# A change to a kernel

A Trainium2 kernel in raw Bass for eight cores. Each change is traced through the code before it is run; then its result is given, and at the end why.

## The inputs

From the reference program:

~~~python
kernel_name = 'mk_seq_postln_d2_jaxref_1024_09e852'
~~~

The reference program's inputs, by name, type and shape, before any split over the cores:

~~~text
L0_attn_x: float32 [8, 2048, 1024]
L0_attn_wq: float32 [1024, 256]
L0_attn_bq: float32 [256]
L0_attn_wqc: float32 [256, 896]
L0_attn_bqc: float32 [896]
L0_attn_wqr: float32 [1024, 128]
L0_attn_bqr: float32 [128]
L0_attn_wkv: float32 [1024, 256]
L0_attn_bkv: float32 [256]
L0_attn_wkr: float32 [1024, 128]
L0_attn_bkr: float32 [128]
L0_attn_wkc: float32 [256, 896]
L0_attn_bkc: float32 [896]
L0_attn_wv: float32 [256, 1024]
L0_attn_bv: float32 [1024]
L0_attn_wo: float32 [1024, 1024]
L0_attn_bo: float32 [1024]
L0_ffn_Wg: float32 [1024, 32]
L0_ffn_W1: float32 [32, 1024, 512]
L0_ffn_W2: float32 [32, 512, 1024]
L0_ffn_W3: float32 [32, 1024, 512]
L0_ffn_Ws1: float32 [1024, 1024]
L0_ffn_Ws2: float32 [1024, 1024]
L0_ffn_Ws3: float32 [1024, 1024]
L1_attn_wq: float32 [64, 1024]
L1_attn_wk: float32 [64, 1024]
L1_attn_wv: float32 [64, 1024]
L1_attn_wo: float32 [1024, 64]
L1_ffn_w_gate: int32 [3072, 1024]
L1_ffn_w_up: int32 [3072, 1024]
L1_ffn_w_down: int32 [1024, 3072]
~~~

## The kernel

This version passes the check below. Parts that the changes do not touch are left out, as marked.

~~~python
import math
import numpy as np
import ml_dtypes
import concourse.bass as bass
import concourse.mybir as mybir
from concourse.bass import IndirectOffsetOnAxis
from concourse.bass_utils import run_bass_kernel_spmd
F32 = mybir.dt.float32
BF16 = mybir.dt.bfloat16
I32 = mybir.dt.int32
U32 = mybir.dt.uint32
U8 = mybir.dt.uint8
AF = mybir.ActivationFunctionType
ALU = mybir.AluOpType
AX = mybir.AxisListType
# ... lines 16 to 26 left out
FIRST = [0]
for _c, _dd in UNITS:
    FIRST.append(FIRST[-1] + 4 * (_c + 1))
NSTEP = FIRST[-1]
STEP = []
for _u, (_c, _dd) in enumerate(UNITS):
    for _kb in range(4 * (_c + 1)):
        STEP.append((_u, _c, _dd, _kb))
MASKED = [0]
for _u, _c, _dd, _kb in STEP:
    MASKED.append(MASKED[-1] + (_kb >= 4 * _c))
NE = 5
PAIR_LAST = {FIRST[8 * _c + 8] // 2 - 1: _c for _c in range(NCH)}
SUMMED = [0]
for _p in range(NSTEP // 2):
    SUMMED.append(SUMMED[-1] + (_p not in PAIR_LAST))
SH0, SH1, FF0, NPASS = 0, 33, 34, 40
# ... lines 44 to 49 left out
SWI = [(SH0, c) for c in range(NCH)] + [(1 + e, None) for e in range(EXP)] \
# ... lines 51 to 55 left out
def source(p):
    if p in (SH0, SH1):
# ... lines 58 to 61 left out
def loads(p):
    if source(p)[0] in ("sh", "direct"):
        return [("wd", p, i) for i in range(6)]
    return [("wl", p)]
# ... lines 66 to 73 left out
def outproj_items(tt):
    out = []
    for hf in range(2):
        out += [([("op", tt, hf, i)], i == 3) for i in range(4)]
        out[-1][0].append(("oe", tt, hf))
    return out
def router_items(tt):
    return [([("tp", tt, 0, 0)], False), ([("tp", tt, 0, 1), ("te", tt, 0)], True),
            ([("tp", tt, 1, 0)], False), ([("tp", tt, 1, 1), ("te", tt, 1)], True),
            ([("rt", tt, 0), ("xt", tt)], False), ([("rt", tt, 1), ("rl", tt)], True),
            ([("rm", tt), ("re", tt)], True)]
def norm_one(c):
    ta, tb, tc, td = [4 * c + i for i in range(4)]
    op = {tt: outproj_items(tt) for tt in (ta, tb, tc, td)}
    rt = {tt: router_items(tt) for tt in (ta, tb, tc, td)}
    for i in range(3):
        op[tc][i][0].append(("L1", ta, i))
        rt[ta][2 * i][0].append(("L1", tc, i))
    op[tc][5][0].append(("L2", ta))
    op[tc][6][0].append(("L3", ta))
    op[td][2][0].append(("L2", tb))
    op[td][4][0].append(("L3", tb))
# ... lines 96 to 108 stand in the diff
    def put(g, *items):
        fixed.setdefault(g, []).extend(items)
    put(12, *[("N", 3, 0, h) for h in range(2)], ("NQ", 3))
    put(14, *[("N", 3, 1, h) for h in range(2)])
    put(15, ("NM", 3))
    put(3, ("B", 2))
    put(18, ("lwo",))
# ... lines 116 to 126 stand in the diff
    for c in range(NCH):
        e = FIRST[8 * c + 8]
        put(e + 2, ("SE", c), ("EV", 8 * c + 7))
        if c < 3:
            for i in range(4):
                put(e + 3 + i, ("RQ", c, i))
            put(e + 7, ("HL", c))
    queue, held, spread, credit = [], False, [], 0.0
    for g in range(NSTEP + 3):
        if g < NSTEP:
            seq.append(("S", g))
        if g >= 3:
            seq.append(("X", g - 3))
            if g % 2 == 0:
# ... lines 141 to 147 stand in the diff
            it = spread.pop(0)
            seq += [it, ("NO",) + it[1:]]
            if not spread:
                queue += norm_one(it[1])
        elif queue and (credit >= 1.0 or spread):
            items, closed = queue.pop(0)
            credit -= 1.0
            seq += items
            held = not closed
    for items, closed in queue:
        seq += items
def tail_steps(seq):
    def flat(slots):
        return [it for items, closed in slots for it in items]
    def gu(c, m):
        return [("gu", SH0, c, m)]
    def up(c, m):
        return [("up", SH0, c, m)]
    def dn(c, m):
        return [("dn", SH0, c, 2 * m), ("dn", SH0, c, 2 * m + 1)]
    def rows(tt):
        return [("tp", tt, 0, 0), ("tp", tt, 0, 1), ("te", tt, 0), ("tp", tt, 1, 0), ("tp", tt, 1, 1), ("te", tt, 1),
                ("xt", tt)]
    def logits(tt):
        return [("rt", tt, 0), ("rt", tt, 1), ("rl", tt)]
    def fold(tt):
        return [("rm", tt), ("re", tt)]
# ... lines 175 to 202 stand in the diff
def expert_steps(seq):
    late = loads(AFTER[0])
    for e in range(EXP):
        for m in range(4):
            seq.append(("eg", e, m))
            if e and m < 3:
                seq += [("ed", e - 1, 2 * m), ("ed", e - 1, 2 * m + 1), ("sc", 3 * (e - 1) + m)]
            if e + 1 < EXP and m < 3:
                b = 3 * (e + 1) + m
                seq.append(("tr", b))
                if b + NXG < NBLK:
                    seq.append(("gt", b + NXG))
            if e and m == 2:
                late += loads(AFTER[e]) if e in AFTER and AFTER[e] < FF0 else []
                if e == 27:
                    seq += [("lx2", c) for c in range(3)]
            take = 1 + m % 2
            seq += late[:take]
            late = late[take:]
    return late
def combine_steps(seq, late):
    for c in range(NCH):
        for m in range(4):
            seq.append(("gu", SH1, c, m))
# ... lines 227 to 231 left out
            else:
# ... lines 233 to 235 left out
                if (c, m) == (1, 1):
                    seq += late + loads(AFTER[31])
                if (c, m) == (2, 0):
                    seq += loads(AFTER[32])
    for tt in range(12, 16):
        combine_tile(seq, tt)
    seq += loads(AFTER[SH1])
    seq += [("Q", 0), ("M2b", 15), ("t2", 14), ("kv", 13), ("kv", 14), ("t2", 15), ("Q", 1), ("My", 15),
            ("kv", 15), ("en",), ("Q", 2), ("LM", 0), ("LM", 1), ("Q", 3)]
def combine_tile(seq, tt):
    for hf in range(2):
        seq.append(("dc", tt, hf))
        n = 2 * tt + hf + NYR
        if n < 32:
            seq.append(("yl", n))
    seq.append(("M2a", tt))
    if tt >= 1:
        seq.append(("M2b", tt - 1))
    if tt >= 2:
        seq.append(("t2", tt - 2))
    if tt >= 3:
        seq.append(("kv", tt - 3))
def last_steps(seq):
# ... lines 259 to 267 left out
    for i, (p, c) in enumerate(FFN_UNITS):
        for m in range(4):
            seq.append(("gu", p, c, m))
            tt = 4 * c + 4 + m
            if p == FF0 and c < 3:
                if m >= 2:
                    seq.append(("t3", tt - 2))
                seq += out(tt)
                if m:
                    seq.append(("N2b", tt - 1))
            if p == FF0 + 1 and c < 3:
                seq += [[("N2b", 4 * c + 7), ("t3", 4 * c + 6)], [("t3", 4 * c + 7)], [], []][m]
            if i:
                q, b = FFN_UNITS[i - 1]
                seq += [("dn", q, b, 2 * m), ("dn", q, b, 2 * m + 1)]
                if q == NPASS - 1:
                    seq.append(("Za", 4 * b + m))
                    if 4 * b + m:
                        seq.append(("Zb", 4 * b + m - 1))
                if m == 3 and b == 3 and q in AFTER:
                    seq += loads(AFTER[q])
    for t in range(4):
        seq += [("dn", NPASS - 1, 3, 2 * t), ("dn", NPASS - 1, 3, 2 * t + 1), ("Za", 12 + t), ("Zb", 11 + t)]
    seq.append(("Zb", 15))
def build_sequence():
    seq = []
    for c in range(NCH):
        seq += [("A", c, m) for m in (4, 5)] + [("RP", c, nm) for nm in "qk"] \
            + [("A", c, m) for m in range(4)] + [("G7", c)] + ([("B", c - 2)] if c >= 2 else [])
        if c + 2 < NCH:
            seq.append(("lx", c + 2))
        if c == 1:
            seq += [("cast", 0), ("cast", 1)]
        for j in range(8):
            seq.append(("V", c, j))
            if c and j % 2:
                seq.append(("N", c - 1, j // 4, j // 2 % 2))
        if c:
            seq += [("NQ", c - 1), ("NM", c - 1)]
        for i in range(14):
            seq.append(("C", c, i))
# ... lines 309 to 316 left out
class SelfSem:
# ... lines 318 to 321 left out
    def mark(self, instr):
        self.n += 1
        return instr.then_inc(self.handle, 1)
    def wait(self):
        self.eng.wait_ge(self.handle, self.n)
class Kern:
    def __init__(self):
# ... lines 329 to 351 left out
        din("diagsel", [128, 8]); din("ones", [128, 128])
# ... lines 353 to 374 left out
        self.diagsel = sb("diagsel_s", [128, 8], F32)
# ... lines 376 to 380 left out
        self.nr = sb("nr", [128, 8], F32)
        self.diag = sb("diag", [128, 8], F32)
        self.mhalf = sb("mhalf", [128, 1], F32)
# ... lines 384 to 402 left out
    def memory(self):
# ... lines 404 to 426 left out
        self.hot = [f(190464 + 1024 * i, 256).rearrange("p (s n) -> p s n", s=2) for i in range(2)]
# ... lines 428 to 467 left out
    def bank(self, slot, n=1):
        b = BANK[slot]
        return self.psum[:, b * 512:(b + n) * 512]
# ... lines 471 to 475 left out
    def use(self, key):
        slot, n = self.filled[key]
        return self["full_" + slot], n, self["free_" + slot], slot
    def stats(self, tt):
        return self.st[:, (tt % 4) * 24:(tt % 4) * 24 + 24]
def pass_end(p):
    if SH0 < p < SH1:
        return ("ed", p - 1, 5)
    return ("dc", 15, 1) if p == SH1 else ("dn", p, 3, 7)
# ... lines 485 to 490 left out
def wait_pass(K, eng, p):
    if BEFORE[p] is not None:
        full, n, free, slot = K.use(pass_end(BEFORE[p]))
# ... lines 494 to 498 left out
        full, n, free, slot = K.use(("op", 15, 1))
        eng.wait_ge(full, n)
    elif p == 3:
        eng.wait_ge(K["score"], NSTEP)
        full, n, free, slot = K.use(("gu", SH0, 2, 3))
# ... lines 504 to 509 left out
    slot = "b%d" % ((28 * c + order) % 6)
    n, free, full = K.take(slot, ("A", c, m))
# ... lines 512 to 523 left out
        full, n, evacuated, slot = K.use(("A", c, 1))
        t.wait_ge(evacuated, n)
    slot = "b%d" % ((28 * c + 6 + j) % 6)
    n, free, full = K.take(slot, ("V", c, j))
# ... lines 528 to 540 left out
        full, n, evacuated, slot = K.use(("A", c, 3))
        t.wait_ge(evacuated, n)
    slot = "b%d" % ((28 * c + 14 + i) % 6)
    n, free, full = K.take(slot, ("C", c, i))
# ... lines 545 to 551 left out
def pe_norms(K, t, c, w, h):
    slot = "f7" if c == 3 else fslot(w)
    if h == 0:
        n, free, full = K.take(slot, ("N", c, w))
# ... lines 556 to 565 left out
def pe_bound(K, t, c):
    n, free, full = K.take("f7", ("B", c))
    t.wait_ge(free, n)
    t.wait_ge(K["diag"], c + 1)
    t.matmul(K.bank("f7")[:, 0:8], K.ones, K.diag, start=True, stop=True).then_inc(full, 1)
def pe_score(K, t, g):
    u, c, dd, kb = STEP[g]
# ... lines 573 to 587 left out
    u, c, dd, kb = STEP[g]
# ... lines 589 to 602 left out
    u, c, dd, kb = STEP[2 * pair]
    if dd == 0 and kb == 0:
        n, free, full = K.take("f6", ("SM", c))
# ... lines 606 to 615 left out
def pe_broadcast(K, t, c, dd):
    slot = "f7" if c < 3 else fslot(dd)
    n, free, full = K.take(slot, ("BC", c, dd))
# ... lines 619 to 625 left out
def pe_outproj(K, t, tt, hf, i):
# ... lines 627 to 629 left out
    if r == 0 and hf == 0 and i == 0:
        for dd in (6, 7):
            full, n, normed, slot = K.use(("BC", c, dd))
            t.wait_ge(normed, n)
    slot = filler(tt, hf)
    if i == 0:
        n, free, full = K.take(slot, ("op", tt, hf))
# ... lines 637 to 646 left out
    slot = filler(tt, hf)
    if i == 0:
        n, free, full = K.take(slot, ("tp", tt, hf))
# ... lines 650 to 659 left out
    slot = filler(tt, tt)
    if i == 0:
        n, free, full = K.take(slot, ("rt", tt))
# ... lines 663 to 672 left out
def pe_table(K, t, j):
    c, i = j // 8, j % 8
    slot = filler(4 * c, 1)
    if i == 0:
        n, free, full = K.take(slot, ("tb", c))
        t.wait_ge(free, n)
    t.wait_ge(K["hot"], j + 1)
    for q in range(2):
        mm = t.matmul(K.bank(slot)[:, 0:192], K.hot[j % 2][:, q, :], K.val[j % 2][:, q, :, :],
# ... lines 682 to 684 left out
    slot = filler(tt, tt + 1)
    n, free, full = K.take(slot, ("rm", tt))
# ... lines 687 to 690 left out
def pe_prefix(K, t, c):
    slot = filler(4 * c, 0)
    n, free, full = K.take(slot, ("pf", c))
# ... lines 694 to 704 left out
    full, n, free, slot = K.use(("A", c, m))
# ... lines 706 to 712 left out
    full, n, free, slot = K.use(("C", c, i))
# ... lines 714 to 716 left out
    a.activation(dst, K.bank(slot), AF.Gelu, bias=b[:, m:m + 1]).then_inc(free, 1)
# ... lines 718 to 721 left out
def act_exp(K, a, g):
    u, c, dd, kb = STEP[g]
    a.wait_ge(K["score"], g + 1)
    if dd == 0 and kb == 0:
        full, n, copied, slot = K.use(("B", c))
# ... lines 727 to 736 left out
    a.activation(K.E[g % NE][:, :, 128 * j:512], ps[:, :, 128 * j:512], AF.Exp,
                 bias=K.negmb[:, c * 8 + dd:c * 8 + dd + 1], scale=0.125).then_inc(K["exp"], 1)
def act_route(K, a, c):
    a.wait_ge(K["rsub"], c + 1)
    a.activation(K.sub, K.sub, AF.Exp)
    a.activation(K.t4, K.t4, AF.Exp).then_inc(K["rexp"], 1)
def rsqrt_guess(K, v, own, x, half, r):
    bits = r.bitcast(I32)
    v.tensor_scalar(half, x, -0.5, None, ALU.mult)
    own.mark(v.tensor_scalar(bits, x.bitcast(I32), 1, None, ALU.arith_shift_right))
    own.wait()
    own.mark(v.tensor_scalar(bits, bits, -1.0, RSQRT_MAGIC, ALU.mult, ALU.add))
def rsqrt_steps(K, v, own, n, half, r, a):
    own.wait()
    for _ in range(n):
        own.mark(v.tensor_tensor(a, r, r, ALU.mult))
        own.wait()
        own.mark(v.tensor_tensor(a, a, half, ALU.mult))
# ... lines 755 to 763 stand in the diff
    if c == 0 and nm == "q":
        v.wait_ge(K["bias"], 16 * 4)
    if nm == "q":
        v.wait_ge(K["cs%d" % (c % 2)], 32 * (c // 2 + 1))
    v.wait_ge(full, n)
    if c:
        v.wait_ge(K["g7"], 2 * c)
    ps, sin, r, x = K.bank(slot), K.sin[c % 2], K.rot[nm], K.rope[nm]
    v.scalar_tensor_tensor(r[0:64, :], ps[64:128, :], K.bA[64:128, m:m + 1], sin[64:128, :], ALU.add, ALU.mult)
    v.scalar_tensor_tensor(r[64:128, :], ps[0:64, :], K.bA[0:64, m:m + 1], sin[0:64, :], ALU.add, ALU.mult)
    v.scalar_tensor_tensor(x, ps, K.bA[:, m:m + 1], K.cos[c % 2], ALU.add, ALU.mult).then_inc(free, 1)
    v.wait_ge(free, n)
    v.tensor_tensor(x, x, r, ALU.add).then_inc(K["roped"], 1)
def dve_value(K, v, c, j):
    tt, hf = 4 * c + j // 2, j % 2
    full, n, free, slot = K.use(("V", c, j))
    v.wait_ge(full, n)
    v.tensor_tensor(K.v[:, tt, 4 * hf:4 * hf + 4, :], K.bank(slot).rearrange("p (d n) -> p d n", d=4),
                    K.bv_b[:, hf * 512:(hf + 1) * 512].rearrange("p (d n) -> p d n", d=4),
                    ALU.add).then_inc(free, 1)
def dve_square(K, v, c, dd):
    if dd < 7:
        full, n, free, slot = K.use(("C", c, dd))
        v.wait_ge(free, n)
    else:
        v.wait_ge(K["g7"], 2 * c + 2)
    if c and dd == 0:
        full, n, free, slot = K.use(("N", c - 1, 1))
# ... lines 792 to 824 stand in the diff
    v.tensor_copy(K.negmb[:, c * 8:(c + 1) * 8], K.bank(slot)[:, 0:8]).then_inc(free, 1)
def dve_mask(K, v, g):
    u, c, dd, kb = STEP[g]
    j = kb - 4 * c
    e = K.E[g % NE][:, :, 128 * j:128 * j + 128]
    v.wait_ge(K["exp"], g + 1)
    v.tensor_tensor(e, e, K.tri.rearrange("p (i n) -> p i n", i=1).broadcast_to([128, 2, 128]),
                    ALU.mult).then_inc(K["msk"], 1)
def dve_evac(K, v, u):
    c, dd = UNITS[u]
    v.wait_ge(K["ctx"], FIRST[u + 1])
    if u >= 8:
        full, n, normed, slot = K.use(("BC", c - 1, dd))
        v.wait_ge(normed, n)
    v.tensor_copy(K.cx[:, dd, :], K.bank("d%d" % (4 + u % 2))).then_inc(K["cxe"], 1)
def dve_sums(K, v, c):
    full, n, free, slot = K.use(("SM", c))
    v.wait_ge(full, n)
# ... lines 843 to 850 left out
    v.tensor_tensor(rec[:, a:512], ps[0:64, a:512], rec[:, a:512], ALU.add).then_inc(free, 1)
def dve_recip(K, v, c, i):
    full, n, free, slot = K.use(("SM", c))
# ... lines 854 to 856 left out
def dve_split(K, v, own, c):
    v.wait_ge(K["rcp"], 4 * c + 4)
    if c:
        full, n, free, slot = K.use(("BC", c - 1, 7))
        v.wait_ge(full, n)
    own.mark(v.tensor_copy(K.hl[0:64, :], K.rec[:, :]))
    own.wait()
    v.tensor_tensor(K.hl[64:128, :], K.rec[:, :], K.hl[0:64, :], ALU.subtract).then_inc(K["hl"], 1)
def dve_norm(K, v, c, dd):
    full, n, free, slot = K.use(("BC", c, dd))
    v.wait_ge(full, n)
    v.wait_ge(K["cxe"], 8 * c + dd + 1)
    v.tensor_tensor(K.q[:, c, dd, :], K.cx[:, dd, :], K.bank(slot), ALU.mult).then_inc(free, 1)
def dve_bias(K, v, own):
    own.mark(v.memset(K.bo2, 0.0))
    own.wait()
    v.wait_ge(K["bo"], 16)
    own.mark(v.tensor_copy(K.bo2[0:1, :], K.bo_f))
    own.wait()
    v.tensor_tensor(K.bo2[32:33, :], K.bo_f, K.bo2[0:1, :], ALU.subtract).then_inc(K["bo2"], 1)
def dve_outproj(K, v, tt, hf):
    full, n, free, slot = K.use(("op", tt, hf))
# ... lines 879 to 882 left out
    v.tensor_tensor(y, y, K.bank(slot), ALU.add).then_inc(free, 1)
    v.wait_ge(free, n)
    v.bn_stats(K.stats(tt)[:, 6 * hf:6 * hf + 6], y).then_inc(K["st"], 1)
def dve_norm1_stats(K, v, own, tt, part):
    s = K.st[:, (tt % 4) * 24:(tt % 4) * 24 + 48].rearrange("p (t w) -> p t w", t=2)
    x, half, a, r = (s[:, :, i:i + 1] for i in (14, 15, 16, 17))
    own.wait()
    if part == 0:
# ... lines 891 to 893 left out
        own.mark(op)
        own.wait()
        own.mark(v.tensor_scalar(x, s[:, :, 13:14], LNEPS, None, ALU.add))
        own.wait()
        rsqrt_guess(K, v, own, x, half, r)
    if part == 1:
        rsqrt_steps(K, v, own, 2, half, r, a)
    if part == 2:
        rsqrt_steps(K, v, own, 1, half, r, a)
        own.mark(v.scalar_tensor_tensor(s[:, :, 18:19], s[:, :, 12:13], -1.0, r, ALU.mult, ALU.mult))
def dve_norm1_row(K, v, own, tt):
    s = K.stats(tt)
    own.wait()
    if tt >= 2:
        v.wait_ge(K["xn%d" % (tt % 2)], 16 * (tt // 2))
    v.tensor_scalar(K.xb[tt % 2], K.y[:, tt, :], s[:, 17:18], s[:, 18:19], ALU.mult, ALU.add).then_inc(K["xb1"], 1)
def dve_norm1_y(K, v, own, tt):
# ... lines 911 to 913 left out
    else:
        own.wait()
    y = K.y[:, tt, :]
    v.tensor_scalar(y, y, s[:, 17:18], s[:, 18:19], ALU.mult, ALU.add).then_inc(K["yn1"], 1)
def dve_transpose32(K, v, tt, hf):
    full, n, free, slot = K.use(("tp", tt, hf))
# ... lines 920 to 931 left out
        full, n, free, slot = K.use(("tp", tt, hf))
# ... lines 933 to 936 left out
def act_norm1_row(K, a, tt):
    if tt == 12:
        full, n, copied, slot = K.use(("tb", 2))
# ... lines 940 to 944 left out
    full, n, free, slot = K.use(("tp", tt, 1))
# ... lines 946 to 952 left out
        full, n, free, slot = K.use(("tp", tt, hf))
# ... lines 954 to 956 left out
    full, n, free, slot = K.use(("rt", tt))
# ... lines 958 to 962 left out
def dve_slots(K, v, own, c):
    full, n, free, slot = K.use(("pf", c))
    v.wait_ge(full, n)
    pr = K.bank(slot)[:, 0:128].rearrange("p (t o e) -> p t o e", t=4, o=1)
    v.tensor_tensor(K.tmp.rearrange("p (t r e) -> p t r e", t=4, r=4),
                    K.oh.rearrange("p (t r e) -> p t r e", t=4, r=4),
                    pr.broadcast_to([128, 4, 4, 32]), ALU.mult).then_inc(free, 1)
    v.wait_ge(free, n)
    own.mark(v.reduce_sum(K.pos.rearrange("p (s o) -> p s o", o=1),
                          K.tmp.rearrange("p (s e) -> p s e", s=16), axis=AX.X))
    if c < 3:
        own.mark(v.reduce_sum(K.mtot.rearrange("p (e o) -> p e o", o=1),
                              K.M.rearrange("p (t e) -> p e t", t=4), axis=AX.X))
    v.wait_ge(K["rexp"], c + 1)
    own.mark(v.reduce_sum(K.se.rearrange("p (t o) -> p t o", o=1),
                          K.sub.rearrange("p (t e) -> p t e", t=4), axis=AX.X))
    own.wait()
    if c < 3:
        own.mark(v.tensor_tensor(K.mrun, K.mrun, K.mtot, ALU.add))
    own.mark(v.tensor_scalar(K.jj, K.pos, 128.0, None, ALU.is_ge))
    own.mark(v.reciprocal(K.se, K.se))
    own.wait()
    own.mark(v.scalar_tensor_tensor(K.jj, K.pos, 256.0, K.jj, ALU.is_ge, ALU.add))
    v.tensor_tensor(K.wt.rearrange("p (t r) -> p t r", t=4), K.t4.rearrange("p (t r) -> p t r", t=4),
                    K.se.rearrange("p (t o) -> p t o", o=1).broadcast_to([128, 4, 4]), ALU.mult)
    own.wait()
    v.scalar_tensor_tensor(K.blk, K.ixf, 3.0, K.jj, ALU.mult, ALU.add)
    v.scalar_tensor_tensor(K.lane, K.jj, -128.0, K.pos, ALU.mult, ALU.add).then_inc(K["slot"], 1)
def dve_place(K, v, j):
# ... lines 992 to 999 left out
    v.tensor_tensor(K.hot[j % 2], lane.broadcast_to([128, 2, 128]), one.broadcast_to([128, 2, 128]),
                    ALU.is_equal)
    for q in range(2):
        s = 2 * i + q
        v.tensor_scalar(K.val[j % 2][:, q, 0, :], K.iota[:, 0:NBLK], K.blk[:, s:s + 1],
                        K.number[:, 16 * c + s:16 * c + s + 1], ALU.is_equal, ALU.mult)
        op = v.tensor_scalar(K.val[j % 2][:, q, 1, :], K.iota[:, 0:NBLK], K.blk[:, s:s + 1],
                             K.wt[:, s:s + 1], ALU.is_equal, ALU.mult)
    op.then_inc(K["hot"], 1)
def dve_table(K, v, own, c):
    full, n, free, slot = K.use(("tb", c))
# ... lines 1011 to 1015 left out
    prior, m, added, s = K.use(("tb", c - 1))
    v.wait_ge(added, m)
    v.tensor_tensor(K.tab, K.tab, new, ALU.add).then_inc(free, 1)
# ... lines 1019 to 1022 left out
    own.mark(v.tensor_scalar(empty, K.tab[:, 0, :], 0.0, float(BIG), ALU.is_equal, ALU.mult))
    own.wait()
    own.mark(v.scalar_tensor_tensor(empty, K.tab[:, 0, :], -1.0, empty, ALU.add, ALU.add))
    own.wait()
    own.mark(v.tensor_copy(K.pair, empty))
    own.wait()
    v.tensor_scalar(K.token, K.pair, 2, None, ALU.arith_shift_right).then_inc(K["tabs"], 1)
def dve_logits(K, v, tt):
    full, n, free, slot = K.use(("rm", tt))
    v.wait_ge(full, n)
    v.tensor_copy(K.lgc[:, (tt % 4) * 32:(tt % 4) * 32 + 32], K.bank(slot)[:, 0:32]).then_inc(free, 1)
def dve_choose(K, v, own, c):
    for r in range(4):
        full, n, free, slot = K.use(("rm", 4 * c + r))
# ... lines 1037 to 1039 left out
    own.mark(op)
    own.wait()
# ... lines 1042 to 1046 left out
    own.mark(op)
# ... lines 1048 to 1052 left out
    own.wait()
    own.mark(v.tensor_copy(K.ixf.rearrange("p (t r) -> p t r", t=4),
                           K.ix8.rearrange("p (t e) -> p t e", t=4)[:, :, 0:4]))
    own.wait()
    own.mark(v.tensor_tensor(K.oh.rearrange("p (s e) -> p s e", s=16),
# ... lines 1058 to 1060 left out
    own.wait()
    own.mark(v.reduce_sum(K.tmp[:, 0:128].rearrange("p (t e) -> p t e", t=4),
                          K.oh.rearrange("p (t r e) -> p t e r", t=4, r=4), axis=AX.X))
    own.wait()
    v.tensor_copy(K.M, K.tmp[:, 0:128]).then_inc(K["M"], 1)
def pe_gate_up(K, t, p, c, m):
    s = SET[p]
    if m == 0:
        t.wait_ge(K[LOADED[p][0]], LOADED[p][1])
        if p == SH0:
# ... lines 1071 to 1080 left out
    slot = "p%d" % (m % 2)
    n, free, full = K.take(slot, ("gu", p, c, m))
# ... lines 1083 to 1092 left out
def pe_down(K, t, p, c, j):
    s, hb = SET[p], K.h[HSLOT[p, c]]
    r, hf = j // 2, j % 2
    if j == 0:
        t.wait_ge(K[LOADED[p][3]], LOADED[p][2])
        for m in (2, 3):
            full, n, multiplied, slot = K.use(("gu", p, c, m))
            t.wait_ge(multiplied, n)
    slot = "d%d" % (4 + hf)
    n, free, full = K.take(slot, ("dn", p, c, j))
# ... lines 1103 to 1110 left out
def pe_down_combine(K, t, tt, hf):
    c, r, i = tt // 4, tt % 4, 2 * tt + hf
    s, hb = SET[SH1], K.h[HSLOT[SH1, c]]
    if r == 0 and hf == 0:
        t.wait_ge(K[LOADED[SH1][3]], LOADED[SH1][2])
        for m in (2, 3):
            full, n, multiplied, slot = K.use(("gu", SH1, c, m))
            t.wait_ge(multiplied, n)
    slot = "d%d" % (4 + hf)
    n, free, full = K.take(slot, ("dc", tt, hf))
# ... lines 1121 to 1136 left out
    slot = "p%d" % (m % 2)
    n, free, full = K.take(slot, ("eg", e, m))
# ... lines 1139 to 1154 left out
    slot = "d%d" % (4 + hf)
    n, free, full = K.take(slot, ("ed", e, j))
# ... lines 1157 to 1162 left out
    slot = fslot(b)
    n, free, full = K.take(slot, ("tr", b))
# ... lines 1165 to 1171 left out
    slot = "d%d" % (4 + tt % 2) if norm == 3 and tt < 4 else fslot(tt)
    n, free, full = K.take(slot, ("t%d" % norm, tt))
# ... lines 1174 to 1180 left out
    slot = fslot(tt)
    n, free, full = K.take(slot, ("kv", tt))
# ... lines 1183 to 1192 left out
    slot = "d%d" % (4 + c % 2)
    n, free, full = K.take(slot, ("Q", c))
# ... lines 1195 to 1203 left out
    n, free, full = K.take("p0", ("en",))
# ... lines 1205 to 1213 left out
    slot = fslot(hf)
    n, free, full = K.take(slot, ("LM", hf))
# ... lines 1216 to 1221 left out
    slot = lslot(tt, hf)
    n, free, full = K.take(slot, ("ou", tt, hf))
# ... lines 1224 to 1230 left out
def act_gate(K, a, p, c, m):
    full, n, free, slot = K.use(("gu", p, c, m))
    a.wait_ge(full, n)
    if p == SH0 and c < 2 and m == 0:
# ... lines 1235 to 1239 left out
    full, n, free, slot = K.use(("eg", e, m))
# ... lines 1241 to 1244 left out
    full, n, free, slot = K.use(("tr", b))
# ... lines 1246 to 1252 left out
    full, n, free, slot = K.use(("ed", e, j))
# ... lines 1254 to 1267 left out
    full, n, free, slot = K.use(("t3", tt - 2) if tt >= 2 else ("t2", tt + 14))
# ... lines 1269 to 1277 left out
    full, n, free, slot = K.use(("t%d" % norm, tt))
# ... lines 1279 to 1282 left out
    full, n, free, slot = K.use(("Q", c))
# ... lines 1284 to 1287 left out
    full, n, free, slot = K.use(("LM", 1))
# ... lines 1289 to 1297 left out
def dve_up(K, v, p, c, m):
    full, n, free, slot = K.use(("gu", p, c, m))
    v.wait_ge(K["silu"], silu_count((p, c), m))
    hb = K.h[HSLOT[p, c]][:, m, :]
    v.tensor_tensor(hb, hb, K.bank(slot, 2)[:, 512:1024], ALU.mult).then_inc(free, 1)
def dve_down(K, v, p, c, j):
    full, n, free, slot = K.use(("dn", p, c, j))
    tt, hf = 4 * c + j // 2, j % 2
    y = K.y[:, tt, hf * 512:(hf + 1) * 512]
    if p == SH0:
# ... lines 1308 to 1312 left out
    else:
        f, m, added, s = K.use(("dn", p - 1, c, j))
        v.wait_ge(added, m)
    v.wait_ge(full, n)
    if p >= FF0:
        v.scalar_tensor_tensor(y, K.bank(slot), INVQ * INVQ, y, ALU.mult, ALU.add).then_inc(free, 1)
    else:
        v.tensor_tensor(y, y, K.bank(slot), ALU.add).then_inc(free, 1)
# ... lines 1321 to 1323 left out
def dve_expert_up(K, v, e, m):
    full, n, free, slot = K.use(("eg", e, m))
    v.wait_ge(K["silu"], silu_count((e + 1, None), m))
    hb = K.h[HSLOT[e + 1, None]][:, m, 0:CAP]
    v.tensor_tensor(hb, hb, K.bank(slot, 2)[:, 512:512 + CAP], ALU.mult).then_inc(free, 1)
def dve_expert_down(K, v, e, j):
# ... lines 1330 to 1332 left out
    full, n, free, slot = K.use(("ed", e, j))
# ... lines 1334 to 1340 left out
    v.tensor_scalar(K.og[b % NOG][:, 0:512], K.bank(slot), K.tab[:, 1, b:b + 1], None,
                    ALU.mult).then_inc(free, 1)
def dve_combine(K, v, tt, hf):
    full, n, free, slot = K.use(("dc", tt, hf))
    f, m, added, s = K.use(("dn", SH0, tt // 4, 2 * (tt % 4) + hf))
# ... lines 1346 to 1348 left out
    v.tensor_tensor(y, y, K.bank(slot), ALU.add).then_inc(free, 1)
    v.wait_ge(free, n)
    v.bn_stats(K.stats(tt)[:, 6 * hf:6 * hf + 6], y).then_inc(K["st"], 1)
def dve_linear_out(K, v, tt, hf):
    full, n, free, slot = K.use(("ou", tt, hf))
# ... lines 1354 to 1356 left out
    v.tensor_tensor(y, y, K.bank(slot), ALU.add).then_inc(free, 1)
# ... lines 1358 to 1368 left out
def dve_norm_row(K, v, tt, norm):
# ... lines 1370 to 1373 left out
        full, n, free, slot = K.use(prior)
        v.wait_ge(full, n)
    v.tensor_scalar(K.xb2[tt % 2], K.y[:, tt, :], s[:, 17:18], s[:, 18:19], ALU.mult,
                    ALU.add).then_inc(K["row%d" % norm], 1)
def dve_keyval(K, v, tt):
    full, n, free, slot = K.use(("kv", tt))
# ... lines 1380 to 1382 left out
    full, n, free, slot = K.use(("en",))
# ... lines 1384 to 1386 left out
    full, n, free, slot = K.use(("LM", 0))
    v.wait_ge(full, n)
    v.tensor_copy(K.l1m[:, 0:512], K.bank(slot)[0:64, :]).then_inc(free, 1)
def dve_final(K, v, tt):
# ... lines 1391 to 1393 left out
    v.tensor_scalar(y, y, s[:, 17:18], s[:, 18:19], ALU.mult, ALU.add).then_inc(K["outv"], 1)
def pool_rstd(K, g, own, tt, norm):
# ... lines 1396 to 1409 left out
    own.mark(g.tensor_scalar(s[:, 14:15], s[:, 13:14], LNEPS, None, ALU.add))
    own.wait()
    own.mark(g.tensor_tensor(s[:, 17:18], s[:, 14:15], K.mhalf, ALU.pow))
    own.wait()
    g.tensor_scalar(s[:, 18:19], s[:, 12:13], s[:, 17:18], -1.0, ALU.mult, ALU.mult).then_inc(K["rs"], 1)
def tensor_program(K, t):
    for it in SEQ:
        kind, at = it[0], it[1:]
# ... lines 1418 to 1423 left out
        elif kind == "N":
            pe_norms(K, t, *at)
        elif kind == "B":
# ... lines 1427 to 1429 left out
        elif kind == "X":
# ... lines 1431 to 1433 left out
        elif kind == "BC":
# ... lines 1435 to 1443 left out
        elif kind == "pf":
            pe_prefix(K, t, *at)
        elif kind == "hot":
            pe_table(K, t, *at)
        elif kind == "gu":
            pe_gate_up(K, t, *at)
        elif kind == "dn":
# ... lines 1451 to 1459 left out
        elif kind in ("t2", "t3"):
# ... lines 1461 to 1471 left out
def scalar_program(K, a):
    for it in SEQ:
        kind, at = it[0], it[1:]
# ... lines 1475 to 1482 left out
        elif kind == "RX":
            act_route(K, a, *at)
        elif kind == "L2" and at[0] >= 12:
# ... lines 1486 to 1490 left out
        elif kind == "gu":
# ... lines 1492 to 1502 left out
        elif kind in ("N2b", "Ny"):
            act_norm_y(K, a, at[0], 3)
        elif kind in ("t2", "t3"):
            act_rows_back(K, a, at[0], int(kind[1]))
        elif kind == "Q":
            act_query(K, a, *at)
        elif kind == "LM" and at[0] == 1:
            act_linear_map(K, a)
        elif kind == "Zb":
            act_final(K, a, *at)
def vector_program(K, v):
    own = SelfSem(v, K["dve"])
    v.memset(K.mrun, 0.0)
    for it in SEQ:
        kind, at = it[0], it[1:]
        if kind == "RP":
            dve_rope(K, v, *at)
            if at == (2, "k"):
                dve_bias(K, v, own)
        elif kind == "V":
            dve_value(K, v, *at)
        elif kind == "C" and at[1] < 7:
            dve_square(K, v, *at)
# ... lines 1526 to 1534 stand in the diff
            if STEP[at[0]][3] >= 4 * STEP[at[0]][1]:
                dve_mask(K, v, *at)
        elif kind == "EV":
            dve_evac(K, v, *at)
        elif kind == "SE":
            dve_sums(K, v, *at)
        elif kind == "RQ":
            dve_recip(K, v, *at)
        elif kind == "HL":
            dve_split(K, v, own, *at)
        elif kind == "NO":
            dve_norm(K, v, *at)
        elif kind == "oe":
            dve_outproj(K, v, *at)
        elif kind == "L1":
            dve_norm1_stats(K, v, own, *at)
        elif kind == "L2" and at[0] < 12:
            dve_norm1_row(K, v, own, *at)
        elif kind == "L3":
# ... lines 1554 to 1562 left out
        elif kind == "R2":
            dve_choose(K, v, own, *at)
        elif kind == "R3":
            dve_slots(K, v, own, *at)
        elif kind == "pl":
            dve_place(K, v, *at)
        elif kind == "tb":
            dve_table(K, v, own, *at)
        elif kind == "up" or (kind == "gu" and at[0] != SH0):
            dve_up(K, v, *at)
        elif kind == "dn":
# ... lines 1574 to 1580 left out
        elif kind in ("M2a", "N2a", "Za"):
            dve_aggregate(K, v, at[0], {"M": 2, "N": 3, "Z": 4}[kind[0]])
# ... lines 1583 to 1588 left out
        elif kind == "LM" and at[0] == 0:
            dve_linear_map(K, v)
        elif kind == "ou":
            dve_linear_out(K, v, *at)
        elif kind == "Zb":
            dve_final(K, v, *at)
def pool_input(K, g, c):
    x = K.d["xt"][c].rearrange("p (k n) -> p k n", k=8)
    for i in range(2):
        g.dma_start(K.xt[c % 2][:, 4 * i:4 * i + 4, :],
                    x[:, 4 * i:4 * i + 4, :]).then_inc(K["xt%d_%d" % (c % 2, i)], 16)
def pool_square(K, g, c, dd):
    if dd < 7:
        full, n, free, slot = K.use(("C", c, 7 + dd))
        g.wait_ge(free, n)
    else:
        g.wait_ge(K["g7"], 2 * c + 1)
    if c and dd == 0:
        full, n, free, slot = K.use(("N", c - 1, 0))
# ... lines 1608 to 1616 stand in the diff
    if i == 0:
        g.wait_ge(K["slot"], 4)
        for j in range(2):
            g.wait_ge(K["xn%d" % j], 128)
            g.wait_ge(K["x1s%d" % j], 128)
    if i == 3:
        g.wait_ge(K["tabs"], 1)
    if i == 4:
        full, n, free, slot = K.use(("gu", SH0, 3, 3))
        g.wait_ge(full, n)
    g.memset(K.xg[i], 0.0).then_inc(K["xgz"], 1)
def pool_gather(K, g, b):
    if b == 0:
        for i in range(3):
            pool_clear(K, g, i)
        g.wait_ge(K["tabs"], 1)
    if b in (3, 4, 5):
        pool_clear(K, g, b)
# ... lines 1635 to 1637 left out
        full, n, free, slot = K.use(("tr", b - NXG))
        g.wait_ge(full, n)
    g.indirect_dma_start(K.xg[b % NXG], None, K.xn1, IndirectOffsetOnAxis(K.token[:, b:b + 1], 0),
                         bounds_check=K.edge["rows"], oob_is_err=False).then_inc(K["xg%d" % (b % NXG)], 16)
def pool_scatter(K, g, b):
    for hf in range(2):
        full, n, evacuated, slot = K.use(("ed", b // 3, 2 * (b % 3) + hf))
# ... lines 1645 to 1648 left out
def pool_weights(K, g, p, i):
    s, (kind, w) = SET[p], source(p)
    if p == SH0 and i in (0, 4):
        full, n, free, slot = K.use(("op", 7 if i == 0 else 11, 1))
# ... lines 1653 to 1661 left out
    s, (kind, w) = SET[p], source(p)
# ... lines 1663 to 1672 left out
def gpsimd_program(K, g):
    own = SelfSem(g, K["pool"])
    K.edge = {"rows": g.to_reg(S - 1), "pairs": g.to_reg(4 * S - 1)}
    wA = K.d["wA"]
    for m in (4, 5, 0, 1, 2, 3):
        g.dma_start(K.wA[:, m], wA[m].rearrange("p (k n) -> p k n", k=8)).then_inc(K["wA%d" % m], 16)
        if m == 4:
            pool_input(K, g, 0)
    g.dma_start(K.wv, K.d["wv"].rearrange("p (k n) -> p k n", k=2)).then_inc(K["wv"], 16)
    g.dma_start(K.wc["k"], K.d["wkc"].rearrange("p (k n) -> p k n", k=2)).then_inc(K["wkc"], 16)
    g.dma_start(K.wc["q"], K.d["wqc"].rearrange("p (k n) -> p k n", k=2)).then_inc(K["wqc"], 16)
    pool_input(K, g, 1)
    own.mark(g.memset(K.mhalf, -0.5))
    for it in SEQ:
        kind, at = it[0], it[1:]
        if kind == "lx":
            full, n, free, slot = K.use(("A", at[0] - 2, 3))
            g.wait_ge(full, n)
            pool_input(K, g, at[0])
        elif kind == "C" and at[1] >= 7:
# ... lines 1693 to 1698 stand in the diff
                g.wait_ge(full, n)
            g.dma_start(K.wo, K.d["wo"].rearrange("p (k n) -> p k n", k=8)).then_inc(K["wo"], 16)
        elif kind == "cast":
            pool_cast(K, g, *at)
        elif kind == "gt":
            pool_gather(K, g, *at)
        elif kind == "sc":
            pool_scatter(K, g, *at)
        elif kind == "wd":
            pool_weights(K, g, *at)
        elif kind == "wl" and source(at[0])[0] == "ffn":
            pool_ffn_weights(K, g, *at)
        elif kind == "wl1":
            pool_linear_weights(K, g)
        elif kind in ("M2a", "N2a", "Za"):
            pool_rstd(K, g, own, at[0], {"M": 2, "N": 3, "Z": 4}[kind[0]])
def sync_rope_tables(K, s, c):
    s.dma_start(K.cos[c % 2], K.d["ropecos"][:, c * 512:(c + 1) * 512]).then_inc(K["cs%d" % (c % 2)], 16)
    s.dma_start(K.sin[c % 2], K.d["ropesin"][:, c * 512:(c + 1) * 512]).then_inc(K["cs%d" % (c % 2)], 16)
def sync_constants(K, s):
# ... lines 1719 to 1723 left out
    s.dma_start(K.diagsel, d["diagsel"]).then_inc(K["const"], 16)
# ... lines 1725 to 1739 left out
        full, n, free, slot = K.use(("C", 3, 13))
# ... lines 1741 to 1747 left out
def sync_last_rows_in(K, s, tt):
    full, n, normed, slot = K.use(("BC", 3, 2 * (tt - 12) + 1))
    s.wait_ge(normed, n)
    full, n, normed, slot = K.use(("BC", 3, 2 * (tt - 12)))
    s.wait_ge(normed, n)
    s.dma_start(K.y[:, tt, :], K.d["xr"][tt * 128:(tt + 1) * 128, :]).then_inc(K["ly3_%d" % (tt - 12)], 16)
def sync_weights(K, s, p):
    wait_pass(K, s, p)
    k = STAGED.index(p - 1)
    s.wait_ge(K["cast%d" % (k % 2)], 16 * (k // 2 + 1))
    s.dma_start(K.w13f[SET[p]], K.stage[k][:, 0:8192]).then_inc(K[LOADED[p][0]], 16)
    s.dma_start(K.w2f[SET[p]], K.stage[k][:, 8192:12288]).then_inc(K[LOADED[p][3]], 16)
def sync_tokens(K, s, c, again):
    if not again:
        s.wait_ge(K["score"], FIRST[31] + 4 * (c + 1))
# ... lines 1763 to 1765 left out
        full, n, free, slot = K.use(("ed", 26, 5))
# ... lines 1767 to 1778 left out
        full, n, free, slot = K.use(("dc", (i - NYR) // 2, (i - NYR) % 2))
# ... lines 1780 to 1784 left out
def sync_program(K, s):
# ... lines 1786 to 1792 left out
    for it in SEQ:
        kind, at = it[0], it[1:]
# ... lines 1795 to 1801 left out
        elif kind == "L2":
# ... lines 1803 to 1826 left out
    K = Kern()
# ... lines 1828 to 1846 left out
def prep_shared(inputs):
# ... lines 1848 to 1858 left out
    out["bA"] = np.ascontiguousarray(np.stack([a["bkv"][0:128], a["bkv"][128:256], a["bq"][0:128],
                                               a["bq"][128:256], a["bqr"], a["bkr"]], axis=1))
# ... lines 1861 to 1865 left out
    emb = np.concatenate([freqs, freqs], axis=1)
# ... lines 1867 to 1875 left out
    out["normsel"] = np.concatenate([np.tile(r < 16, (128, 1)), np.tile(r >= 16, (128, 1))], axis=1).astype(bf)
# ... lines 1877 to 1880 left out
    dd = np.arange(8)[None, :]
    out["diagsel"] = (p == 32 * (dd % 4) + 16 * (dd // 4)).astype(f)
# ... lines 1883 to 1887 left out
    out["wex"] = np.stack([np.concatenate([tiles(w["W1"][e], 8), tiles(w["W3"][e], 8),
                                           tiles(w["W2"][e], 4)], axis=1) for e in range(EXP)])
    cut = [slice(512 * i, 512 * (i + 1)) for i in range(6)]
    out["wsh"] = np.stack([np.concatenate([tiles(w["Ws1"][:, c], 8), tiles(w["Ws3"][:, c], 8),
                                           tiles(w["Ws2"][c], 4)], axis=1) for c in cut[:2]])
    gate, up = (np.asarray(inputs["L1_ffn_w_" + nm]).T for nm in ("gate", "up"))
    down = np.asarray(inputs["L1_ffn_w_down"]).T
    out["wff"] = np.stack([np.concatenate([tiles(gate[:, c], 8), tiles(up[:, c], 8),
                                           tiles(down[c], 4)], axis=1) for c in cut]).astype(np.int32)
    l1 = {nm: np.asarray(inputs["L1_attn_" + nm], f).T for nm in ("wq", "wk", "wv", "wo")}
    out["l1wq"] = tiles(l1["wq"], 8)
    out["l1wkv"] = tiles(np.concatenate([l1["wk"], l1["wv"]], axis=1), 8)
    out["l1wo"] = np.ascontiguousarray(l1["wo"])
    return out
def kernel(**inputs):
    x = np.asarray(inputs["L0_attn_x"], np.float32)
    shared = prep_shared(inputs)
    K = build_program()
    in_maps = []
    for c in range(8):
# ... lines 1908 to 1911 left out
        in_maps.append(m)
    res = run_bass_kernel_spmd(K.nc, in_maps, core_ids=list(range(8)))
    return np.stack([np.asarray(r["y_out"]) for r in res.results], axis=0)
~~~

## The check

Each version is built for the chip and then run in the instruction-level simulator with its race detector on. The run must end, and the outputs must be finite and agree with the reference within bounds. A version can fail by a data race, a semaphore race, a deadlock, NaN or inf, wrong values, a read of memory that it has not written, or a refusal by the build. The simulator fills memory that was never written with NaN and refuses most reads of bytes that still belong to an earlier tile.

## Change 1, to the kernel above

~~~diff
--- before.py
+++ after.py
@@ -96,13 +96,20 @@
     for late, tt in ((tb, tc), (tc, td)):
         rt[late][4][0].append(("L2", tt))
         rt[late][5][0].append(("L3", tt))
+    if c:
+        op[tb][0][0].insert(0, ("R2", c - 1))
+        op[tb][4][0].insert(0, ("R3", c - 1))
+        op[tb][6][0].append(("pl", 8 * c - 8))
+        op[tb][7][0].append(("pl", 8 * c - 7))
+        op[tb] = op[tb][:4] + [([("RX", c - 1), ("pf", c - 1)], True)] + op[tb][4:] + slot_table(c - 1)
     out = op[ta] + op[tb] + op[tc] + op[td] + rt[ta] + rt[tb] + rt[tc] + rt[td]
-    out += [([("R2", c)], True), ([], True), ([("RX", c), ("pf", c)], True), ([], True), ([("R3", c)], True)]
-    j = 8 * c
-    out += [([("pl", j), ("pl", j + 1)], True)]
-    for i in range(0, 6, 2):
-        out += [([("hot", j + i), ("pl", j + i + 2), ("hot", j + i + 1), ("pl", j + i + 3)], False)]
-    return out + [([("hot", j + 6), ("hot", j + 7), ("tb", c)], True)]
+    if c == 2:
+        out += [([("R2", c)], True), ([], True), ([], True), ([("RX", c), ("pf", c)], True), ([], True)]
+        out += [([("R3", c)], True), ([], True), ([("pl", 8 * c), ("pl", 8 * c + 1)], True)] + slot_table(c)
+    return out
+def slot_table(c):
+    out = [([("hot", 8 * c + i)] + ([("pl", 8 * c + i + 2)] if i < 6 else []), False) for i in range(7)]
+    return out + [([("hot", 8 * c + 7), ("tb", c)], True)]
 PACE = 0.9
 def attention_steps(seq):
     fixed = {}
@@ -116,11 +123,13 @@
     put(24, ("B", 3))
     put(19, ("cast", 2))
     put(22, ("cast", 3))
-    for k in range(4, 14):
+    for k in range(4, 10):
         put(46 + 25 * (k - 4), ("cast", k))
-    put(285, *[("wd", SH0, i) for i in range(6)])
-    put(296, ("cast", 14))
-    put(320, ("cast", 15))
+    put(188, *[("wd", SH0, i) for i in range(4)])
+    for k in range(10, 13):
+        put(206 + 25 * (k - 10), ("cast", k))
+    put(270, ("wd", SH0, 4), ("wd", SH0, 5))
+    put(288, ("cast", 13))
     for u in range(31):
         if u % 8 != 7:
             put(FIRST[u + 1] + 2, ("EV", u))
@@ -141,7 +150,7 @@
                 seq.append(("SM", (g - 4) // 2))
         seq += fixed.get(g, [])
         for c in range(3):
-            if g == FIRST[8 * c + 8] + 8:
+            if g == FIRST[8 * c + 8] + 10:
                 spread = [("BC", c, dd) for dd in range(8)]
         credit = min(credit + PACE, 2.0)
         if spread and not held:
@@ -175,28 +184,33 @@
     seq += [("lt", c) for c in range(3)]
     seq += [("RQ", 3, i) for i in range(4)] + [("HL", 3)] + gu(0, 0) + gu(0, 1)
     for dd in range(8):
-        seq += [("BC", 3, dd), ("NO", 3, dd)] + (up(0, 0) if dd == 5 else [])
+        seq += [("BC", 3, dd), ("NO", 3, dd)]
         if dd % 2:
             seq += [("ly3", 12 + dd // 2)]
-    seq += up(0, 1) + gu(0, 2)
-    seq += flat(outproj_items(12)) + flat(outproj_items(13)) + loads(1)
-    seq += [("L1", 12, i) for i in range(3)] + up(0, 2) + gu(0, 3)
-    seq += flat(outproj_items(14)) + [("L3", 12), ("L2", 12), ("L3", 13)] + flat(outproj_items(15))
-    seq += loads(2) + rows(12) + [("L2", 13)] + rows(13) + [("L1", 14, i) for i in range(3)] + up(0, 3) + gu(1, 0)
-    seq += logits(12) + [("L3", 14), ("L2", 14)] + fold(12) + logits(13) + [("L3", 15)] + rows(14) + [("L2", 15)]
-    seq += fold(13) + up(1, 0) + gu(1, 1) + rows(15) + logits(14) + fold(14) + logits(15) + up(1, 1) + fold(15)
-    seq += [("R2", 3)] + gu(1, 2) + [("RX", 3), ("pf", 3)] + up(1, 2) + gu(1, 3) + [("R3", 3)]
-    seq += [("pl", 24), ("pl", 25)]
+        if dd == 4:
+            seq += up(0, 0)
+    seq += up(0, 1) + gu(0, 2) + [("cast", 14)] + loads(1)
+    seq += flat(outproj_items(12)) + up(0, 2) + gu(0, 3) + flat(outproj_items(13))
+    seq += [("L1", 12, i) for i in range(3)] + up(0, 3) + gu(1, 0)
+    seq += flat(outproj_items(14)) + [("L3", 12), ("L2", 12), ("L3", 13)] + dn(0, 0) + flat(outproj_items(15))
+    seq += loads(2) + rows(12) + [("L2", 13)] + dn(0, 1) + rows(13) + [("L1", 14, i) for i in range(3)]
+    seq += up(1, 0) + gu(1, 1) + logits(12) + [("L3", 14), ("L2", 14)] + dn(0, 2) + fold(12) + logits(13)
+    seq += [("L3", 15)] + up(1, 1) + dn(0, 3) + fold(13) + rows(14) + [("L2", 15)] + gu(1, 2) + rows(15)
+    seq += logits(14) + up(1, 2) + gu(1, 3) + fold(14) + logits(15) + up(1, 3) + dn(1, 0) + fold(15)
+    seq += [("R2", 3)] + gu(2, 0) + [("RX", 3), ("pf", 3)] + up(2, 0) + gu(2, 1) + [("R3", 3)]
+    seq += [("pl", 24), ("pl", 25)] + up(2, 1) + gu(2, 2)
     for j in range(24, 32):
         seq += [("hot", j)] + ([("pl", j + 2)] if j < 30 else [])
-    seq += up(1, 3) + dn(0, 0) + [("tb", 3)] + [("gt", b) for b in range(4)]
-    seq += dn(0, 1) + dn(0, 2) + dn(0, 3)
-    for c in (2, 3):
-        for m in range(4):
-            seq += gu(c, m) + up(c, m) + dn(c - 1, m)
-        if c == 2:
-            seq += loads(3)
-    seq += [("gt", 4), ("gt", 5)]
+        if j == 25:
+            seq += up(2, 2) + gu(2, 3)
+        if j == 27:
+            seq += up(2, 3) + dn(1, 1)
+        if j == 29:
+            seq += dn(1, 2) + dn(1, 3)
+    seq += [("tb", 3)] + [("gt", b) for b in range(4)] + loads(3)
+    for m in range(4):
+        seq += gu(3, m) + up(3, m) + dn(2, m)
+    seq += [("gt", 4), ("gt", 5), ("cast", 15)]
     seq += dn(3, 0) + dn(3, 1) + dn(3, 2) + dn(3, 3)
     for b in range(3):
         seq += [("tr", b), ("gt", b + NXG)]
@@ -755,9 +769,6 @@
         own.wait()
         own.mark(v.scalar_tensor_tensor(r, a, 1.5, r, ALU.add, ALU.mult))
         own.wait()
-def rsqrt(K, v, own, x, half, r, a):
-    rsqrt_guess(K, v, own, x, half, r)
-    rsqrt_steps(K, v, own, 3, half, r, a)
 def dve_rope(K, v, c, nm):
     m = 4 if nm == "q" else 5
     full, n, free, slot = K.use(("A", c, m))
@@ -792,33 +803,17 @@
         v.wait_ge(full, n)
     x = K.k[:, c, dd, :]
     v.tensor_tensor(K.sq[:, 8 + dd, :], x, x, ALU.mult).then_inc(K["sqk"], 1)
-def dve_query_norms(K, v, own, c):
-    full, n, free, slot = K.use(("N", c, 0))
+def dve_norm_max(K, v, own, c, w):
+    full, n, free, slot = K.use(("N", c, w))
     v.wait_ge(full, n)
-    own.mark(v.reduce_max(K.nr[:, 0:1], K.bank(slot), axis=AX.X))
-    own.wait()
-    v.tensor_scalar(K.nr[:, 1:2], K.nr[:, 0:1], 1.0, None, ALU.mult).then_inc(free, 1)
-def dve_bound(K, v, own, c):
-    full, n, free, slot = K.use(("N", c, 1))
-    v.wait_ge(full, n)
-    own.mark(v.reduce_max(K.nr[:, 2:3], K.bank(slot), axis=AX.X))
-    own.wait()
     if c:
+        v.wait_ge(K["diag"], c)
+    if w == 0 or c == 0:
+        v.reduce_max(K.nr[:, 3 * w:3 * w + 1], K.bank(slot), axis=AX.X).then_inc(free, 1)
+    else:
+        own.mark(v.reduce_max(K.nr[:, 2:3], K.bank(slot), axis=AX.X))
+        own.wait()
         v.tensor_tensor(K.nr[:, 3:4], K.nr[:, 3:4], K.nr[:, 2:3], ALU.max).then_inc(free, 1)
-    else:
-        v.tensor_copy(K.nr[:, 3:4], K.nr[:, 2:3]).then_inc(free, 1)
-    v.wait_ge(free, n)
-    own.mark(v.tensor_tensor(K.nr[:, 4:5], K.nr[:, 1:2], K.nr[:, 3:4], ALU.mult))
-    own.wait()
-    own.mark(v.tensor_scalar(K.nr[:, 4:5], K.nr[:, 4:5], 1e-20, None, ALU.max))
-    own.wait()
-    rsqrt(K, v, own, K.nr[:, 4:5], K.nr[:, 5:6], K.nr[:, 6:7], K.nr[:, 7:8])
-    own.mark(v.tensor_scalar(K.nr[:, 6:7], K.nr[:, 6:7], K.nr[:, 4:5], -0.125, ALU.mult, ALU.mult))
-    own.wait()
-    if c:
-        full, n, free, slot = K.use(("B", c - 1))
-        v.wait_ge(full, n)
-    v.tensor_scalar(K.diag, K.diagsel, K.nr[:, 6:7], None, ALU.mult).then_inc(K["diag"], 1)
 def dve_negmb(K, v, c):
     full, n, free, slot = K.use(("B", c))
     v.wait_ge(full, n)
@@ -1526,9 +1521,9 @@
             if at[1] == 6:
                 dve_square(K, v, at[0], 7)
         elif kind == "NQ":
-            dve_query_norms(K, v, own, *at)
+            dve_norm_max(K, v, own, at[0], 0)
         elif kind == "NM":
-            dve_bound(K, v, own, *at)
+            dve_norm_max(K, v, own, at[0], 1)
         elif kind == "B":
             dve_negmb(K, v, *at)
         elif kind == "S":
@@ -1608,9 +1603,26 @@
         g.wait_ge(full, n)
     x = K.q[:, c, dd, :]
     g.tensor_tensor(K.sq[:, dd, :], x, x, ALU.mult).then_inc(K["sqq"], 1)
+def pool_bound(K, g, own, c):
+    for w in range(2):
+        full, n, free, slot = K.use(("N", c, w))
+        g.wait_ge(free, n)
+    nr = lambda i: K.nr[:, i:i + 1]
+    own.mark(g.tensor_scalar(nr(4), nr(0), nr(3), 1e-20, ALU.mult, ALU.add))
+    own.wait()
+    own.mark(g.tensor_tensor(nr(5), nr(4), K.mhalf, ALU.pow))
+    own.wait()
+    own.mark(g.tensor_scalar(nr(6), nr(5), nr(4), -0.125, ALU.mult, ALU.mult))
+    own.wait()
+    if c:
+        full, n, free, slot = K.use(("B", c - 1))
+        g.wait_ge(full, n)
+    g.tensor_scalar(K.diag, K.diagsel, nr(6), None, ALU.mult).then_inc(K["diag"], 1)
 def pool_cast(K, g, k):
     if k >= 2:
         g.wait_ge(K["cast%d" % (k % 2)], 16 * (k // 2))
+    if k == 14:
+        g.wait_ge(K["ly3_1"], 16)
     g.dma_start(K.stage[k], K.d["wex"][STAGED[k]],
                 max_dma_last_dim=4096).then_inc(K["cast%d" % (k % 2)], 16)
 def pool_clear(K, g, i):
@@ -1693,6 +1705,8 @@
             pool_square(K, g, at[0], at[1] - 7)
             if at[1] == 13:
                 pool_square(K, g, at[0], 7)
+        elif kind == "NM":
+            pool_bound(K, g, own, *at)
         elif kind == "lwo":
             for w in range(2):
                 full, n, free, slot = K.use(("N", 3, w))
~~~

### Trace

1. Hunks in diff order.
 - `norm_one`: for c = 1, 2 the routing of chunk c-1 (R2, RX, pf, R3, pl, hot, tb) moves into `op[tb]`; c = 2 also routes itself. New `slot_table`.
 - `attention_steps`: casts 4..13 and SH0 weight loads get new positions; casts 14 and 15 leave.
 - BC spread starts at +10 instead of +8.
 - `tail_steps`: gu/up/dn of SH0 are interleaved earlier; cast 14, loads(1), loads(3) and cast 15 move.
 - `rsqrt` is removed; `dve_query_norms` and `dve_bound` become `dve_norm_max`; their arithmetic moves to Pool in `pool_bound` (`nr`, `diag`, semaphores `diag`, `pool`).
 - `pool_cast` gains a wait on `ly3_1`.

2. Routing counts. `norm_one` is called for c = 0, 1, 2. `norm_one(0)` routes nothing, `norm_one(1)` routes chunk 0, `norm_one(2)` routes chunks 1 and 2, the tail routes 3. Each R2, RX, pf, R3, tb appears once, in ascending order, so `rsub` and `rexp` at c+1 match. `op[tb]` has eight entries, so indices 0, 4, 6, 7 exist. The edits precede the list split, so R3 lands after the pf slot.

3. Slot table for c = 1: `pl 0` and `pl 1` are attached to entries 6 and 7. Then hot 0/pl 2, hot 1/pl 3, and so on to hot 5/pl 7, hot 6, hot 7/tb. Eight pl and eight hot, ascending. `pl j+2` follows `hot j`, as two `K.hot` buffers require, and `pe_table` waits `K["hot"]` at j+1 for an earlier item. No cycle.

4. Could another group enter the filler bank while the table accumulates? Entries 0..6 are `False`, so `held` stays set until the tb entry, and `spread` needs `not held`. The pf slot sits after entry 3, where outproj's hf 0 is closed. In the attention phase the accumulator is not interrupted.

5. Are the logits overwritten before R2 reads them? R2(0) stands before `op[tb][0]` of `norm_one(1)`; `lgc` is rewritten only by the `re` items in that list's `rt` part, later on the same engine, with self-semaphore waits in between. `M` is rewritten by R2(c), after R3(c-1) waited on the pf result. Both close.

6. SH0 weights at g = 188 and 270. `pool_weights` still has `K.use(("op", 7 if i == 0 else 11, 1))` before i = 0 and i = 4. Starts are FIRST[8] = 32, FIRST[16] = 96, FIRST[24] = 192. At 0.9 slots per step `op(7,1)` falls near 170 and `op(11,1)` near 257. If either fell later, Pool would only wait: NM 3 is at 15 and lwo at 18, and no PE outproj item needs a later Pool cast. The bodies after the wait are left out, but the waits themselves did not move.

7. Casts run 2, 3, 4..9, 10..12, 13, 14, 15: ascending, so `16 * (k // 2)` is always met by an earlier cast. Cast 14 waits `ly3_1` at 16; that is tt = 13, issued at dd = 3 in the BC loop, before the cast. Sync waits there on BC(3, 2) and BC(3, 3), both earlier. No cycle.

8. Tail gu/up on two p slots. gu(0,2) follows up(0,0); gu(0,3) follows up(0,1); gu(1,0) follows up(0,2); gu(1,1) follows up(0,3); gu(1,2) follows up(1,0); gu(1,3) follows up(1,1); gu(2,0) follows up(1,2); gu(2,1) follows up(1,3); gu(2,2) follows up(2,0); gu(2,3) follows up(2,1); gu(3,0) follows up(2,2). Each slot is released by an earlier item.

9. Down steps. dn(0,0) follows up(0,3); dn(1,0) follows up(1,3); dn(2,0) follows up(2,3). If h has two slots, gu(2,0) follows dn(0,3) and gu(3,0) follows dn(1,3); the Trainium skill's tensor-engine page says MATMULs start and complete in program order, so a gate waiting on the gu result is behind those reads. `HSLOT` and the extra wait of `act_gate` for `c < 2` are left out. gu(1,0) now stands before op(14) and op(15); even if that gate waited on op(15,1), op(15,1) needs only DVE evacuations and nothing later on ACT.

10. dn(1,1..3) run between hot 27 and tb 3. They use `d4`/`d5`; tb uses `filler(12, 1)`, whose body is left out. If that were a d bank this would block. The printed `"d%d" % ... else fslot(tt)` sets d slots apart from `fslot`, and BC for c = 3 uses `fslot` just ahead of these fillers; this suggests f banks, without proving it.

11. loads(2) still follows outproj 15; loads(3) follows gu(2,3), which `wait_pass` names for p == 3. gt 4 follows gu(3,3), which `pool_clear` needs for i = 4. loads(1) moved before outproj 12; its wait is left out, and a wait on op items would delay but not cycle. Casts 14 and 15 precede the expert loads in `expert_steps`; a staged pass wanting cast 15 among loads(1)..(3) would contradict the list's order, though `STAGED` is left out.

12. `pool_bound` reads nr(0) and nr(3). DVE writes them with `reduce_max` for c = 0; for c > 0 nr(2) is reduced, marked, waited, then maxed into nr(3). Each ends in `.then_inc(free, 1)`, once per N as before. Pool waits both `free` counts. GpSimd touches no PSUM here, only SBUF.

13. Overwrite hazards: DVE waits `K["diag"]` at c before writing nr(0) again, so Pool's c-1 chain has finished; that wait also puts Pool's old read of nr(6) before the new write, through `free`. `K.diag` is rewritten only after `B(c-1)` full. The Pool chain waits on its own semaphore between steps, and `mhalf` is marked on that semaphore before.

14. `diagsel` now has Pool as reader. Any order DVE had on that load before its old diag write came from a wait outside the removed blocks' own lines, or from N full; both precede the new `reduce_max` and reach Pool through `free`. The arithmetic is -0.125·nr4·nr4^-0.5 = -0.125·sqrt(nr4), with 1e-20 added in place of a max: the same bound. `pow` with `mhalf` has the form used in `pool_rstd`.

15. Deadlock around diag: NQ(c) needs NM(c-1), earlier; `pool_bound(c)` needs B(c-1), issued before it (B 2 at g = 3, NM 3 at 15; B 3 at 24). `put(24, ("B", 3))` waits diag 4 from NM 3. All backward.

16. Forecast: no printed line gives a fault. The riskiest new access is Pool's read of `nr` and write of `diag`, closed by `g.wait_ge(free, n)` and DVE's `v.wait_ge(K["diag"], c)`. The remaining doubt is in unseen memory overlays and waits touched by the reordered tail: a race first, a cycle next.

Verdict before the run: it passes the check (chance of passing: 75 in 100).

### Result

The version deadlocked.

~~~text
DeadlockException: Deadlock detected!
simulate(): machine quiescent with 5 timeline(s) still parked — deadlock:
  Core 0: ACT waits for PE, PE waits for ACT.
  Core 0: ACT is stuck at I-17243 (EventSemaphore, just before kernel.py:751): score (Sem134) is 44 and must be >= 45. PE I-1004 (Matmult, kernel.py:597) would add 1, but comes 6 instructions after I-998, where PE is stuck; 275 more instructions would add to it.
  Core 0: PE is stuck at I-998 (EventSemaphore, just before kernel.py:637): free_f7 (Sem129) is 9 and must be >= 10. ACT I-18099 (TensorCopy, kernel.py:945) would add 1, but comes 856 instructions after I-17243, where ACT is stuck; 203 more instructions would add to it.
  Core 0: SP is stuck at I-20508 (EventSemaphore, just before kernel.py:1819): xb1 (Sem199) is 0 and must be >= 1. ACT I-18097 (TensorCopy, kernel.py:938) would add 1, but comes 854 instructions after I-17243, where ACT is stuck; 15 more instructions would add to it.
  Core 0: PL is stuck at I-19446 (EventSemaphore, just before kernel.py:1670): full_f7 (Sem130) is 10 and must be >= 59. PE I-1001 (Matmult, kernel.py:637) would add 1, but comes 3 instructions after I-998, where PE is stuck; 202 more instructions would add to it.
  Core 0: DVE is stuck at I-13332 (EventSemaphore, just before kernel.py:834): free_f7 (Sem129) is 9 and must be >= 10. ACT I-18099 (TensorCopy, kernel.py:945) would add 1, but comes 856 instructions after I-17243, where ACT is stuck; 203 more instructions would add to it.
~~~

## Trying a fix

DVE is stuck before kernel.py:834, by line count the tensor_copy of `dve_evac`, on free_f7 >= 10. The f7 fills counted before `("BC", 0, 0)` are likely nine (three N, four B, two of N 3), so the tenth release is `("NO", 0, 0)`, on DVE itself. FIRST[9] is likely 40, so EV 8 enters `fixed` at g = 42. The changed `+ 10` also starts the spread at 32 + 10 = 42, after `seq += fixed.get(g, [])`: EV 8 precedes the NO it waits for. PE's next broadcast, then ACT on score 45, Pool and SP follow. A repair must put NO(0, 0) before EV 8. Starting chunk 0 at g = 41 does so and keeps `+ 10` for chunks 1 and 2, whose EV 16 and EV 24 fall at +14 and +18.

~~~diff
--- before.py
+++ after.py
@@ -151,5 +151,5 @@
         seq += fixed.get(g, [])
         for c in range(3):
-            if g == FIRST[8 * c + 8] + 10:
+            if g == FIRST[8 * c + 8] + 9 + (c > 0):
                 spread = [("BC", c, dd) for dd in range(8)]
         credit = min(credit + PACE, 2.0)
~~~

At g = 41 the queue is empty and nothing is held, so BC(0, 0) and NO(0, 0) are listed one step before EV 8; HL 0 at 39 still precedes them. Later broadcasts of chunk 0 come one per step against eight steps per evacuation. Chunks 1 and 2 have four and eight steps of room. The run stopped early, so the reordered tail, its left-out waits and the memory overlays remain untested and could show a second fault. Chance of passing: 77 in 100.

The patched version passed the check.

The run confirms that listing NO(0, 0) at g = 41, ahead of EV 8, cures the deadlock; the patched version was not run on a chip. It adds no wait. It gives up one of the two steps by which the change delayed the chunk 0 spread. The f7 tally and FIRST[9] = 40 rest on left-out lines, as the try said. Moving EV 8 one step later in `put(FIRST[u + 1] + 2, ("EV", u))` is another place to mend, untried.

## Why change 1 failed

The deciding rule is in-order execution on one engine: a wait cannot be met by an instruction listed after it on the same engine. The Trainium skill's PSUM page calls VectorE's queue strict FIFO, so a chip would hang too (not run). Before the change the chunk 0 spread opened at g = 40, two steps ahead of the evacuation, and nothing but that distance kept the normalization first; no printed line checks the order. The message's ACT–PE pair follows from the VectorE self-wait, which it does not name: the ACT copy it offers is a later increment of the same semaphore.

The trace in hindsight. Step 1 listed "BC spread starts at +10 instead of +8", but no later step took up that hunk. Step 15, "All backward", traced only the diag waits, and step 16's "no printed line gives a fault" then left the spread shift unexamined. Step 1 also misread the casts: casts 4 to 9 keep `46 + 25 * (k - 4)`, and of 4..13 only 10 to 13 move; this has no part in the fault.

Step 6 already had FIRST[8] = 32. Adding the 4 * (1 + 1) steps of unit 8 and comparing the two insertion points, then reading `if u >= 8:` with `v.wait_ge(normed, n)`, would have shown the self-wait.

The doubts kept in step 16, overlays and the reordered tail, lay elsewhere; VectorE stops at the evacuation listed at step 42 of the attention phase, and PE at the broadcast listed at step 43. The patched version leaves the tail as the change made it and passes.

To carry over. When a schedule shifts an item by a constant, recompute for every chunk, the shortest first, the position of every item on the same engine that waits for it, including the order of insertion when both land on one step.
